# A change to a kernel

A Trainium2 kernel in Tile for eight cores. Each change is traced through the code before it is run; then its result is given, and at the end why.

## The inputs

From the reference program:

~~~python
kernel_name = 'mk_seq_postln_d1_jaxref_r4_4009cc'
~~~

The reference program's inputs, by name, type and shape, before any split over the cores:

~~~text
L0_attn_x: bfloat16 [2, 4096, 256]
L0_attn_sin: bfloat16 [1024, 16]
L0_attn_cos: bfloat16 [1024, 16]
L0_attn_decay: bfloat16 [16, 2, 1]
L0_attn_Wq: bfloat16 [256, 256]
L0_attn_Wv: bfloat16 [256, 256]
L0_attn_Wo: bfloat16 [256, 256]
L0_attn_Wg: bfloat16 [256, 256]
L0_attn_ln_g: bfloat16 [256]
L0_attn_ln_b: bfloat16 [256]
L0_ffn_gate_W: bfloat16 [256, 8]
L0_ffn_W1: bfloat16 [8, 256, 512]
L0_ffn_b1: bfloat16 [8, 512]
L0_ffn_W2: bfloat16 [8, 512, 256]
L0_ffn_b2: bfloat16 [8, 256]
~~~

## The kernel

This version passes the check below. Lines that stand in the diff are not repeated here, as marked.

~~~python
# ... lines 1 to 7 stand in the diff
I32 = mybir.dt.int32
U32 = mybir.dt.uint32
ACT = mybir.ActivationFunctionType
ALU = mybir.AluOpType
# ... lines 12 to 40 stand in the diff
        for k in range(3):
            s = r % 4 - 1 - k
# ... lines 43 to 48 stand in the diff
    nc = tc.nc
    V, S, G, T = nc.vector, nc.scalar, nc.gpsimd, nc.tensor
# ... lines 51 to 377 stand in the diff
~~~

## The check

Each version is built for the chip and then run in the instruction-level simulator with its race detector on. The run must end, and the outputs must be finite and agree with the reference within bounds. A version can fail by a data race, a semaphore race, a deadlock, NaN or inf, wrong values, a read of memory that it has not written, or a refusal by the build. The simulator fills memory that was never written with NaN and refuses most reads of bytes that still belong to an earlier tile. Tile gives a tile its slot at its first write; tiles of one tag take their slots in the order in which the code first writes them, while other ready work may be reordered; a deadlock over slots is found when the kernel is built.

## Change 1, to the kernel above

~~~diff
--- before.py
+++ after.py
@@ -1,7 +1,8 @@
 import numpy as np
 import ml_dtypes
 import concourse.bass as bass
-import concourse.tile as tile
+import concourse.libnrt as libnrt
+import concourse.replica_groups as rgroups
 from concourse import mybir
 F = mybir.dt.float32
 B = mybir.dt.bfloat16
@@ -12,29 +13,33 @@
 AX = mybir.AxisListType
 C = 56
 CP = 64
-NH = 2
-NB = 4
+CH = [2, 2, 2, 2]
 EPS = 1e-5
-K_ID, K_DG, K_OFF, K_TRI, K_ONE, K_HM, K_IO, K_E8, K_BIT, K_ONES, K_ID2 = 0, 128, 256, 384, 512, 513, 545, 609, 617, 624, 752
-K_N = 880
-def _consts():
-    t = np.zeros((128, K_N), np.float32)
-    t[:, K_ID:K_ID + 128] = np.eye(128)
-    t[:, K_DG:K_DG + 128] = np.eye(128) - 1.0 / 256
-    t[:, K_OFF:K_OFF + 128] = -1.0 / 256
+_A = [("id", 128), ("hm", 32), ("bit", 7), ("one", 1), ("e8", 8)]
+_B = [("dg", 128), ("off", 128), ("tri", 128), ("io", 64), ("id2", 128), ("dm", 256), ("lm", 1)]
+def _offsets(spec):
+    o, n = {}, 0
+    for k, w in spec:
+        o[k] = slice(n, n + w)
+        n += w
+    return o, n
+def _tables():
     p = np.arange(128)
-    t[:, K_TRI:K_TRI + 128] = (p[:, None] < p[None, :])
-    t[:, K_ONE] = 1.0 / 256
-    for j in range(2):
-        for h in range(16):
-            t[:, K_HM + j * 16 + h] = (j * 8 + p // 16 == h)
-    t[:, K_IO:K_IO + 64] = np.arange(64)[None]
-    t[:, K_E8:K_E8 + 8] = np.arange(8)[None]
-    for b in range(7):
-        t[:, K_BIT + b] = ((127 - p) >> b) & 1
-    t[:, K_ONES:K_ONES + 128] = 1.0
-    t[:, K_ID2:K_ID2 + 128] = 2 * np.eye(128)
-    return t.astype(ml_dtypes.bfloat16)
+    v = {
+        "id": np.eye(128),
+        "hm": np.stack([(j * 8 + p // 16)[:, None] == np.arange(16)[None] for j in range(2)], 1).reshape(128, 32),
+        "bit": np.stack([((127 - p) >> b) & 1 for b in range(7)], 1),
+        "one": np.full((128, 1), 1.0 / 256),
+        "e8": np.tile(np.arange(8), (128, 1)),
+        "dg": np.eye(128) - 1.0 / 256,
+        "off": np.full((128, 128), -1.0 / 256),
+        "tri": p[:, None] < p[None, :],
+        "io": np.tile(np.where(np.arange(64) < C, np.arange(64) + 1, 300), (128, 1)),
+        "id2": 2 * np.eye(128),
+        "dm": np.tile(np.array([[float(i < 16 and i % 8 == e) for i in range(32)] for e in range(8)]).reshape(1, 256), (128, 1)),
+        "lm": -((p % 32 >= 8) & (p % 32 < 16)).astype(np.float32)[:, None],
+    }
+    return [np.concatenate([np.asarray(v[k], np.float32) for k, _ in s], 1).astype(ml_dtypes.bfloat16) for s in (_A, _B)]
 def _carry_masks():
     m = np.zeros((8, 128, 3, 8), np.float32)
     for r in range(8):
@@ -43,6 +48,10 @@
             if s >= 0:
                 m[r, :, k, (r // 4) * 4 + s] = 1.0
     return m.reshape(8, 128 * 24)
+def _phys(arm, r):
+    return libnrt.logical_to_physical_core_id(arm.logical - arm.logical % 8 + r, arm.node_id_4)
+def _mask(arm, s, r):
+    return rgroups.get_dma_mask_from_physical(_phys(arm, s), _phys(arm, r))
 def input_shard_spec():
     return {"L0_attn_x": ("core_a", ("core_b", "hbm"), None)}
 def kernel(tc, ins, outs):
@@ -51,327 +60,409 @@
     x = ins["L0_attn_x"]
     out = outs[0]
     pid = nc.gpsimd.partition_id()
-    cst_d = nc.inline_tensor(_consts())
+    spid = nc.sync.partition_id()
+    ta, tb = _tables()
+    ca_d = nc.inline_tensor(ta)
+    cb_d = nc.inline_tensor(tb)
     msk_d = nc.inline_tensor(_carry_masks())
-    with tc.sbuf_pool(name="sb", bufs=1) as sb, tc.sbuf_pool(name="wk", bufs=2) as wk, \
+    (oa, na), (ob_, nb_) = _offsets(_A), _offsets(_B)
+    N8 = len(CH)
+    with tc.sbuf_pool(name="sb", bufs=1) as sb, tc.sbuf_pool(name="wk", bufs=3) as wk, \
             tc.psum_pool(name="ps", bufs=2) as ps:
+        eall = sb.tile([128, 8, 2], F, name="eall")
+        every = sb.tile([128, 8, 8 * 256], B, name="every")
         xt = sb.tile([128, 8, 256], B, name="xt")
-        cst = sb.tile([128, K_N], B, name="cst")
+        csa = sb.tile([128, na], B, name="csa")
+        csb = sb.tile([128, nb_], B, name="csb")
+        K = {k: csa[:, s] for k, s in oa.items()}
+        K.update({k: csb[:, s] for k, s in ob_.items()})
         dec = sb.tile([128, 32], B, name="dec")
+        wr = {n: sb.tile([128, 2, 256], B, name="r" + n) for n in ("Wv", "Wq", "Wg", "Wo")}
+        rows = sb.tile([36, 128], B, name="rows")
+        gw = sb.tile([128, 2, 8], B, name="gw")
+        b2b = sb.tile([128, 256], B, name="b2b")
+        cmask = sb.tile([128, 3, 8], F, name="cmask")
+        W1 = sb.tile([128, 8, 2, 512], B, name="W1")
+        W2 = sb.tile([128, 8, 4, 256], B, name="W2")
+        def wload(eng, n):
+            eng.dma_start(wr[n][:], ins["L0_attn_" + n][:].rearrange("(k p) d -> p k d", p=128))
         nc.sync.dma_start(dec[:], ins["L0_attn_decay"][:].rearrange("h a b -> (h a b)").unsqueeze(0).to_broadcast([128, 32]))
-        for hf in range(2):
-            nc.sync.dma_start(xt[:, hf * 4:hf * 4 + 4], x[0, hf * 512:hf * 512 + 512, :].rearrange("(b p) d -> p b d", p=128))
-        nc.scalar.dma_start(cst[:], cst_d[:])
-        wr = {}
-        for n in ("Wv", "Wq", "Wg", "Wo"):
-            wr[n] = sb.tile([128, 2, 256], B, name="r" + n)
-            nc.scalar.dma_start(wr[n][:], ins["L0_attn_" + n][:].rearrange("(k p) d -> p k d", p=128))
-        rows = sb.tile([36, 128], B, name="rows")
+        nc.scalar.dma_start(csa[:], ca_d[:])
+        nc.sync.dma_start(xt[:, 0:4], x[0, 0:512, :].rearrange("(b p) d -> p b d", p=128))
+        nc.scalar.dma_start(xt[:, 4:8], x[0, 512:1024, :].rearrange("(b p) d -> p b d", p=128))
+        wload(nc.sync, "Wv")
+        warm = sb.tile([128, 1], F, name="warm")
+        G.memset(warm[:], 0.0)
+        S.activation(warm[:], warm[:], ACT.Tanh)
+        wload(nc.scalar, "Wq")
+        wload(nc.sync, "Wg")
+        nc.scalar.dma_start(csb[:], cb_d[:])
+        wload(nc.sync, "Wo")
         nc.sync.dma_start(rows[0:32], ins["L0_ffn_b1"][:].rearrange("e (c p) -> (e c) p", p=128))
         nc.sync.dma_start(rows[32:34], ins["L0_attn_ln_g"][:].rearrange("(c p) -> c p", p=128))
         nc.sync.dma_start(rows[34:36], ins["L0_attn_ln_b"][:].rearrange("(c p) -> c p", p=128))
-        gw = sb.tile([128, 2, 8], B, name="gw")
         nc.sync.dma_start(gw[:], ins["L0_ffn_gate_W"][:].rearrange("(k p) e -> p k e", p=128))
-        b2r = sb.tile([128, 256], B, name="b2r")
-        G.memset(b2r[:], 0.0)
-        for b in range(NB):
-            nc.sync.dma_start(b2r[b * 32:b * 32 + 8], ins["L0_ffn_b2"][:])
-        cmask = sb.tile([128, 3, 8], F, name="cmask")
         G.dma_start(cmask[:].rearrange("p a b -> p (a b)"), msk_d[bass.ds(pid, 1), :].rearrange("o (p c) -> (o p) c", p=128))
-        W1 = sb.tile([128, 8, 2, 512], B, name="W1")
-        W2 = sb.tile([128, 8, 4, 256], B, name="W2")
-        for e in range(0, 8, 2):
-            for k in range(2):
-                nc.sync.dma_start(W1[:, e:e + 2, k], ins["L0_ffn_W1"][e:e + 2, k * 128:k * 128 + 128, :].rearrange("e p h -> p e h"))
-            nc.sync.dma_start(W2[:, e:e + 2], ins["L0_ffn_W2"][e:e + 2].rearrange("e (c p) d -> p e c d", p=128))
-        ident = cst[:, K_ID:K_ID + 128]
-        ones = cst[:, K_ONES:K_ONES + 128]
+        ident = K["id"]
         mh = sb.tile([128, 1], F, name="mh")
         G.memset(mh[:], -0.5)
         def rsq(o, v, shp):
             G.tensor_scalar(o, v, EPS, None, ALU.add)
             G.tensor_tensor(o, o, mh[:].to_broadcast(shp), ALU.pow)
-        lamr = sb.tile([128, 16], F, name="lamr")
-        V.tensor_copy(lamr[:], dec[:].rearrange("p (h a) -> p h a", a=2)[:, :, 1])
-        bitf = sb.tile([128, 7], F, name="bitf")
-        V.tensor_copy(bitf[:], cst[:, K_BIT:K_BIT + 7])
+        sq = sb.tile([128, 10, 16], F, name="sq")
+        V.tensor_copy(sq[:, 0], dec[:].rearrange("p (h a) -> p h a", a=2)[:, :, 1])
+        for b in range(9):
+            V.tensor_tensor(sq[:, b + 1], sq[:, b], sq[:, b], ALU.mult)
+        dd = sb.tile([128, 7, 16], F, name="dd")
+        V.scalar_tensor_tensor(dd[:], sq[:, 0:7], 1.0, K["bit"].unsqueeze(2).to_broadcast([128, 7, 16]), ALU.subtract, ALU.mult)
+        V.tensor_scalar(dd[:], dd[:], 1.0, None, ALU.add)
+        da = sb.tile([128, 3, 16], F, name="da")
+        V.tensor_tensor(da[:], dd[:, 0:3], dd[:, 3:6], ALU.mult)
+        V.tensor_tensor(dd[:, 0], da[:, 0], da[:, 1], ALU.mult)
+        V.tensor_tensor(dd[:, 1], da[:, 2], dd[:, 6], ALU.mult)
+        P = sb.tile([128, 8, 16], F, name="P")
+        V.tensor_tensor(P[:, 7], dd[:, 0], dd[:, 1], ALU.mult)
+        V.tensor_tensor(P[:, 6], P[:, 7], sq[:, 7], ALU.mult)
+        V.tensor_tensor(P[:, 4:6], P[:, 6:8], sq[:, 8].unsqueeze(1).to_broadcast([128, 2, 16]), ALU.mult)
+        V.tensor_tensor(P[:, 0:4], P[:, 4:8], sq[:, 9].unsqueeze(1).to_broadcast([128, 4, 16]), ALU.mult)
+        Pb = sb.tile([128, 8, 16], B, name="Pb")
+        V.tensor_copy(Pb[:], P[:])
         lamc = sb.tile([128, 2], F, name="lamc")
         tmp16 = sb.tile([128, 2, 16], F, name="tmp16")
-        hm = cst[:, K_HM:K_HM + 32].rearrange("p (j h) -> p j h", j=2)
-        V.tensor_tensor(tmp16[:], hm, lamr[:].unsqueeze(1).to_broadcast([128, 2, 16]), ALU.mult)
-        V.tensor_reduce(lamc[:], tmp16[:], AX.X, ALU.add)
-        P = sb.tile([128, 8, 16], F, name="P")
-        sq = [lamr]
-        for b in range(7):
-            t = wk.tile([128, 16], F, name="pt")
-            V.tensor_scalar(t[:], sq[b][:], 1.0, bitf[:, b:b + 1], ALU.subtract, ALU.mult)
-            if b == 0:
-                V.tensor_scalar(P[:, 7], t[:], 1.0, None, ALU.add)
+        hm = K["hm"].rearrange("p (j h) -> p j h", j=2)
+        def cp(eng, dst, src):
+            if eng is S:
+                S.copy(dst, src)
             else:
-                V.scalar_tensor_tensor(P[:, 7], t[:], 1.0, P[:, 7], ALU.add, ALU.mult)
-            n = sb.tile([128, 16], F, name="sq%d" % b)
-            V.tensor_tensor(n[:], sq[b][:], sq[b][:], ALU.mult)
-            sq.append(n)
-        for j in range(6, -1, -1):
-            V.tensor_tensor(P[:, j], P[:, j + 1], sq[7][:], ALU.mult)
-        Pb = sb.tile([128, 8, 16], B, name="Pb")
-        V.tensor_copy(Pb[:], P[:])
-        lk = sb.tile([128, 2], F, name="lk")
-        V.tensor_tensor(lk[:], lamc[:], lamc[:], ALU.mult)
-        for _ in range(9):
-            V.tensor_tensor(lk[:], lk[:], lk[:], ALU.mult)
-        coef = sb.tile([128, 2, 8], F, name="coef")
-        for j in range(2):
-            V.scalar_tensor_tensor(coef[:, j], cmask[:, 2], lk[:, j:j + 1], cmask[:, 1], ALU.mult, ALU.add)
-            V.scalar_tensor_tensor(coef[:, j], coef[:, j], lk[:, j:j + 1], cmask[:, 0], ALU.mult, ALU.add)
-        def transposes(dst, srcs, eng):
-            p = ps.tile([128, 4, 128], B, name="tp", bufs=2)
+                eng.tensor_copy(dst, src)
+        def transposes(dst, srcs, eng, tag):
+            p = ps.tile([128, 4, 128], B, name=tag)
             for i, s_ in enumerate(srcs):
                 T.transpose(p[:, i], s_, ident)
-            if eng is S:
-                S.copy(dst, p[:, 0:len(srcs)])
-            else:
-                eng.tensor_copy(dst, p[:, 0:len(srcs)])
+            cp(eng, dst, p[:, 0:len(srcs)])
         xT = sb.tile([128, 2, 1024], B, name="xT")
         wT = {}
         def wtrans(n, eng):
             wT[n] = sb.tile([128, 2, 256], B, name="t" + n)
             transposes(wT[n][:].rearrange("p k (c q) -> p k c q", q=128).rearrange("p k c q -> p (k c) q"),
-                       [wr[n][:, c, k * 128:k * 128 + 128] for k in range(2) for c in range(2)], eng)
-        for hf in range(2):
-            for k in range(2):
-                transposes(xT[:, k, hf * 512:hf * 512 + 512].rearrange("p (b q) -> p b q", q=128),
-                           [xt[:, hf * 4 + b, k * 128:k * 128 + 128] for b in range(4)], V if k else S)
-        wtrans("Wv", V)
-        zp = ps.tile([128, 2, 16], F, name="mm", bufs=4)
+                       [wr[n][:, c, k * 128:k * 128 + 128] for k in range(2) for c in range(2)], eng, "ph")
+        def xtrans(b0, eng, tag):
+            transposes(xT[:, :, b0 * 128:b0 * 128 + 256].rearrange("p k (b q) -> p k b q", q=128),
+                       [xt[:, b0 + b, k * 128:k * 128 + 128] for k in range(2) for b in range(2)], eng, tag)
+        def transposes2(b0, eng, tag):
+            p = ps.tile([128, 2, 2, 128], B, name=tag)
+            for k in range(2):
+                for b in range(2):
+                    T.transpose(p[:, k, b], xt[:, b0 + b, k * 128:k * 128 + 128], ident)
+            cp(eng, xT[:, :, b0 * 128:b0 * 128 + 256], p[:].rearrange("p k b q -> p k (b q)"))
+        wtrans("Wv", S)
+        zp = ps.tile([128, 2, 16], F, name="fa", bufs=3)
         for k in range(2):
             for j in range(8):
                 T.matmul(zp[:, k], xt[:, j, k * 128:k * 128 + 128], Pb[:, j], start=j == 0, stop=j == 7)
         zb = sb.tile([128, 2, 16], B, name="zb")
         V.tensor_copy(zb[:], zp[:])
-        ep = ps.tile([128, 2, 16], F, name="mm", bufs=4)
+        ep = ps.tile([128, 2, 16], F, name="fa", bufs=3)
         for j in range(2):
             for k in range(2):
                 T.matmul(ep[:, j], wT["Wv"][:, k, j * 128:j * 128 + 128], zb[:, k], start=k == 0, stop=k == 1)
         V.tensor_tensor(tmp16[:], ep[:], hm, ALU.mult)
         eloc = sb.tile([128, 2], F, name="eloc")
         V.tensor_reduce(eloc[:], tmp16[:], AX.X, ALU.add)
-        eall = sb.tile([128, 8, 2], F, name="eall")
-        with tc.collective(replica_groups=[list(range(8))], shared_outs=[eall[:]], sems=1) as cc:
+        with tc.collective(replica_groups=[list(range(8))], shared_outs=[eall[:], every[:]], sems=1 + N8) as cc:
             inc = cc.remote_dma_broadcast_einops(eall[:], eloc[:], remote_sem=cc.sems[0], repeat="R p f -> S p R f")
             cc.wait_inc(cc.sems[0], inc, acquire=[eall[:]])
-        ct = sb.tile([128, 2, 8], F, name="ct")
-        V.tensor_tensor(ct[:], eall[:].rearrange("p r j -> p j r"), coef[:], ALU.mult)
-        carry = sb.tile([128, 2], F, name="carry")
-        V.tensor_reduce(carry[:], ct[:], AX.X, ALU.add)
-        wtrans("Wq", S)
-        wtrans("Wg", V)
-        cols = sb.tile([128, 36], F, name="cols")
-        pc = ps.tile([128, 4, 128], B, name="tp", bufs=2)
-        T.transpose(pc[:, 0, 0:36], rows[:], ident[0:36, 0:36])
-        V.tensor_copy(cols[:], pc[:, 0, 0:36])
-        gb = sb.tile([128, 4], F, name="gb")
-        V.tensor_scalar(gb[:], cols[:, 32:36], 0.5, None, ALU.mult)
-        WoG = sb.tile([128, 2, 264], B, name="WoG")
-        WoB = sb.tile([128, 2, 264], B, name="WoB")
-        po = ps.tile([128, 4, 128], B, name="tp", bufs=2)
-        for k in range(2):
-            for c in range(2):
-                T.transpose(po[:, k * 2 + c], wr["Wo"][:, c, k * 128:k * 128 + 128], ident)
-        pg = ps.tile([128, 2, 8], F, name="mm", bufs=4)
-        for k in range(2):
-            for c in range(2):
-                T.matmul(pg[:, k], wr["Wo"][:, c, k * 128:k * 128 + 128], gw[:, c], start=c == 0, stop=c == 1)
-        for k in range(2):
-            for (w, o) in ((WoG, 0), (WoB, 2)):
-                sc = gb[:, o + k:o + k + 1]
-                V.tensor_scalar(w[:, k, 0:256], po[:, 2 * k:2 * k + 2].rearrange("p a b -> p (a b)"), sc, None, ALU.mult)
-                V.tensor_scalar(w[:, k, 256:264], pg[:, k], sc, None, ALU.mult)
-        Ig = sb.tile([128, 2, 264], B, name="Ig")
-        G.memset(Ig[:], 0.0)
-        for k in range(2):
-            G.tensor_copy(Ig[:, k, k * 128:k * 128 + 128], ident)
-            G.tensor_copy(Ig[:, k, 256:264], gw[:, k])
-        pe = ps.tile([128, 8], F, name="mm", bufs=4)
-        for k in range(2):
-            T.matmul(pe[:], ones, gw[:, k], start=k == 0, stop=k == 1)
-        gsum = sb.tile([128, 8], F, name="gsum")
-        V.tensor_copy(gsum[:], pe[:])
-        e8 = sb.tile([128, 8], F, name="e8")
-        V.tensor_copy(e8[:], cst[:, K_E8:K_E8 + 8])
-        st = sb.tile([128, 2, 1024], F, name="st")
-        every = sb.tile([128, NH, 8, NB * 256], B, name="every")
-        b1c = lambda e, c: cols[:, e * 4 + c:e * 4 + c + 1]
-        for hf in range(NH):
-            ts = slice(hf * 512, hf * 512 + 512)
-            y = wk.tile([128, 2, 512], B, name="y")
-            g2 = wk.tile([128, 2, 512], B, name="g2")
-            z1 = wk.tile([128, 2, 512], B, name="z1")
-            sy = wk.tile([128, 2, 512], B, name="sy")
+            V.tensor_copy(W1[:, 0, 0, 0:2], eloc[:])
+            for e in range(0, 8, 2):
+                for k in range(2):
+                    nc.sync.dma_start(W1[:, e:e + 2, k], ins["L0_ffn_W1"][e:e + 2, k * 128:k * 128 + 128, :].rearrange("e p h -> p e h"))
+                nc.sync.dma_start(W2[:, e:e + 2], ins["L0_ffn_W2"][e:e + 2].rearrange("e (c p) d -> p e c d", p=128))
+            transposes2(0, V, "py")
+            wtrans("Wq", S)
+            wtrans("Wg", S)
+            V.tensor_tensor(tmp16[:], hm, sq[:, 0].unsqueeze(1).to_broadcast([128, 2, 16]), ALU.mult)
+            V.tensor_reduce(lamc[:], tmp16[:], AX.X, ALU.add)
+            lk = sb.tile([128, 2], F, name="lk")
+            V.tensor_tensor(tmp16[:], hm, sq[:, 9].unsqueeze(1).to_broadcast([128, 2, 16]), ALU.mult)
+            V.tensor_reduce(lk[:], tmp16[:], AX.X, ALU.add)
+            V.tensor_tensor(lk[:], lk[:], lk[:], ALU.mult)
+            coef = sb.tile([128, 2, 8], F, name="coef")
             for j in range(2):
-                def proj(n):
-                    p = ps.tile([128, 512], F, name="mm", bufs=4)
+                V.scalar_tensor_tensor(coef[:, j], cmask[:, 2], lk[:, j:j + 1], cmask[:, 1], ALU.mult, ALU.add)
+                V.scalar_tensor_tensor(coef[:, j], coef[:, j], lk[:, j:j + 1], cmask[:, 0], ALU.mult, ALU.add)
+            ct = sb.tile([128, 2, 8], F, name="ct")
+            V.tensor_tensor(ct[:], eall[:].rearrange("p r j -> p j r"), coef[:], ALU.mult)
+            carry = sb.tile([128, 2], F, name="carry")
+            V.tensor_reduce(carry[:], ct[:], AX.X, ALU.add)
+            cols = sb.tile([128, 36], F, name="cols")
+            pc = ps.tile([128, 4, 128], B, name="py")
+            T.transpose(pc[:, 0, 0:36], rows[:], ident[0:36, 0:36])
+            V.tensor_copy(cols[:], pc[:, 0, 0:36])
+            gb = sb.tile([128, 4], F, name="gb")
+            V.tensor_scalar(gb[:], cols[:, 32:36], 0.5, None, ALU.mult)
+            nb1 = sb.tile([128, 32], F, name="nb1")
+            G.tensor_scalar(nb1[:], cols[:, 0:32], -1.0, None, ALU.mult)
+            WoG = sb.tile([128, 2, 264], B, name="WoG")
+            WoB = sb.tile([128, 2, 264], B, name="WoB")
+            po = ps.tile([128, 4, 128], B, name="ph")
+            for k in range(2):
+                for c in range(2):
+                    T.transpose(po[:, k * 2 + c], wr["Wo"][:, c, k * 128:k * 128 + 128], ident)
+            pg = ps.tile([128, 2, 8], F, name="py")
+            for k in range(2):
+                for c in range(2):
+                    T.matmul(pg[:, k], wr["Wo"][:, c, k * 128:k * 128 + 128], gw[:, c], start=c == 0, stop=c == 1)
+            for k in range(2):
+                for (w, o) in ((WoG, 0), (WoB, 2)):
+                    sc = gb[:, o + k:o + k + 1]
+                    src = po[:, 2 * k:2 * k + 2].rearrange("p a b -> p (a b)")
+                    if o == 0:
+                        S.activation(w[:, k, 0:256], src, ACT.Copy, scale=sc)
+                    else:
+                        V.tensor_scalar(w[:, k, 0:256], src, sc, None, ALU.mult)
+                    V.tensor_scalar(w[:, k, 256:264], pg[:, k], sc, None, ALU.mult)
+            Ig = sb.tile([128, 2, 264], B, name="Ig")
+            G.memset(Ig[:], 0.0)
+            for k in range(2):
+                G.tensor_copy(Ig[:, k, k * 128:k * 128 + 128], ident)
+                G.tensor_copy(Ig[:, k, 256:264], gw[:, k])
+            ones = sb.tile([128, 128], B, name="ones")
+            G.memset(ones[:], -1.0)
+            pe = ps.tile([128, 8], F, name="py")
+            for k in range(2):
+                T.matmul(pe[:], ones[:], gw[:, k], start=k == 0, stop=k == 1)
+            gsn = sb.tile([128, 8], F, name="gsn")
+            V.tensor_copy(gsn[:], pe[:])
+            e8 = sb.tile([128, 8], F, name="e8")
+            G.tensor_copy(e8[:], K["e8"])
+            b1m = sb.tile([128, 8, 4, 32], B, name="b1m")
+            for c in range(4):
+                G.tensor_tensor(b1m[:, :, c], K["dm"].rearrange("p (e i) -> p e i", e=8),
+                                cols[:, c:c + 29:4].unsqueeze(2).to_broadcast([128, 8, 32]), ALU.mult)
+            lmf = sb.tile([128, 1], F, name="lmf")
+            G.tensor_copy(lmf[:], K["lm"])
+            hTs = [sb.tile([128, 4, max(CH) * C + 8], B, name="hT%d" % i) for i in range(4)]
+            for h in hTs:
+                G.memset(h[:], 0.0)
+            st = sb.tile([128, 2, 1024], F, name="st")
+            D = [dict() for _ in CH]
+            first = [sum(CH[:i]) for i in range(N8)]
+            def bias2():
+                pb2 = ps.tile([128, 256], F, name="py")
+                for e in range(8):
+                    for c in range(4):
+                        T.matmul(pb2[c * 32:c * 32 + 32], b1m[:, e, c], W2[:, e, c], start=e == 0, stop=e == 7)
+                bh = sb.tile([128, 256], B, name="bh")
+                V.tensor_copy(bh[:], pb2[:])
+                V.scalar_tensor_tensor(b2b[:], bh[:], lmf[:], pb2[:], ALU.mult, ALU.add)
+                nc.sync.dma_start(b2b[16:24], ins["L0_ffn_b2"][:])
+            def front(ci):
+                d = D[ci]
+                NB, b0 = CH[ci], first[ci]
+                n = NB * 128
+                ts = slice(b0 * 128, b0 * 128 + n)
+                if ci:
+                    transposes2(b0, S if ci % 2 else V, "fa")
+                def proj(w):
+                    p = ps.tile([128, 2, n], F, name="fa", bufs=3)
+                    for j in range(2):
+                        for k in range(2):
+                            T.matmul(p[:, j], wT[w][:, k, j * 128:j * 128 + 128], xT[:, k, ts], start=k == 0, stop=k == 1)
+                    return p
+                y = wk.tile([128, 2, n], B, name="y")
+                g2 = wk.tile([128, 2, n], B, name="g2")
+                z1 = wk.tile([128, 2, n], B, name="z1")
+                sy = wk.tile([128, 2, n], B, name="sy")
+                pgt = proj("Wg")
+                th = wk.tile([128, 2, n], B, name="th")
+                S.activation(th[:], pgt[:], ACT.Tanh, scale=0.5)
+                V.scalar_tensor_tensor(g2[:], th[:], 1.0, pgt[:], ALU.add, ALU.mult)
+                pv = proj("Wv")
+                for j in range(2):
+                    ini = carry[:, j:j + 1] if ci == 0 else st[:, j, b0 * 128 - 1:b0 * 128]
+                    V.tensor_tensor_scan(st[:, j, ts], lamc[:, j:j + 1].to_broadcast([128, n]), pv[:, j], ini, ALU.mult, ALU.add)
+                pq = proj("Wq")
+                V.tensor_tensor(y[:], pq[:], st[:, :, ts], ALU.mult)
+                pcn = ps.tile([128, 2, n], F, name="fa", bufs=3)
+                for j in range(2):
                     for k in range(2):
-                        T.matmul(p[:], wT[n][:, k, j * 128:j * 128 + 128], xT[:, k, ts], start=k == 0, stop=k == 1)
-                    return p
-                pv = proj("Wv")
-                ini = carry[:, j:j + 1] if hf == 0 else st[:, j, hf * 512 - 1:hf * 512]
-                V.tensor_tensor_scan(st[:, j, ts], lamc[:, j:j + 1].to_broadcast([128, 512]), pv[:], ini, ALU.mult, ALU.add)
-                pq = proj("Wq")
-                V.tensor_tensor(y[:, j], pq[:], st[:, j, ts], ALU.mult)
-                pgt = proj("Wg")
-                th = wk.tile([128, 512], B, name="th")
-                S.activation(th[:], pgt[:], ACT.Tanh, scale=0.5)
-                V.scalar_tensor_tensor(g2[:, j], th[:], 1.0, pgt[:], ALU.add, ALU.mult)
-            for j in range(2):
-                pcn = ps.tile([128, 512], F, name="mm", bufs=4)
-                for k in range(2):
-                    T.matmul(pcn[:], cst[:, K_DG:K_DG + 128] if k == j else cst[:, K_OFF:K_OFF + 128], y[:, k], start=k == 0, stop=k == 1)
-                S.activation(sy[:, j], pcn[:], ACT.Square)
-                V.tensor_tensor(z1[:, j], pcn[:], g2[:, j], ALU.mult)
-            pst = ps.tile([128, NB], F, name="sm", bufs=1)
-            for b in range(NB):
-                for j in range(2):
-                    T.matmul(pst[:, b:b + 1], sy[:, j, b * 128:b * 128 + 128], cst[:, K_ONE:K_ONE + 1], start=j == 0, stop=j == 1)
-            ry = wk.tile([128, NB], F, name="ry")
-            V.tensor_copy(ry[:], pst[:])
-            rsq(ry[:], ry[:], [128, NB])
-            r = wk.tile([128, NB, 264], F, name="r")
-            mv = wk.tile([128, NB, 2], F, name="mv")
-            for b in range(NB):
-                bs = slice(b * 128, b * 128 + 128)
-                pa = ps.tile([128, 264], F, name="mm", bufs=4)
-                for j in range(2):
-                    T.matmul(pa[:], z1[:, j, bs], WoG[:, j], start=j == 0, stop=j == 1)
-                pb = ps.tile([128, 264], F, name="mm", bufs=4)
-                for j in range(2):
-                    T.matmul(pb[:], g2[:, j, bs], WoB[:, j], start=j == 0, stop=False)
-                for j in range(2):
-                    T.matmul(pb[:], xT[:, j, hf * 512 + b * 128:hf * 512 + b * 128 + 128], Ig[:, j], start=False, stop=j == 1)
-                cx = wk.tile([128, 264], F, name="cx")
-                S.copy(cx[:], pb[:])
-                V.scalar_tensor_tensor(r[:, b], pa[:], ry[:, b:b + 1], cx[:], ALU.mult, ALU.add)
-                bst = wk.tile([128, V.BN_STATS_DIM], F, name="bst")
-                V.bn_stats(bst[:], r[:, b, 0:256])
-                V.bn_aggr(mv[:, b], bst[:])
-            r1 = wk.tile([128, NB], F, name="r1")
-            rsq(r1[:], mv[:, :, 1], [128, NB])
-            nm = wk.tile([128, NB], F, name="nm")
-            V.scalar_tensor_tensor(nm[:], mv[:, :, 0], -1.0, r1[:], ALU.mult, ALU.mult)
-            x1 = wk.tile([128, NB, 256], B, name="x1")
-            for b in range(NB):
-                S.activation(x1[:, b], r[:, b, 0:256], ACT.Identity, bias=nm[:, b:b + 1], scale=r1[:, b:b + 1])
-            lg = wk.tile([128, NB, 8], F, name="lg")
-            lt = wk.tile([128, NB, 8], F, name="lt")
-            bc8 = lambda a: a.unsqueeze(2).to_broadcast([128, NB, 8])
-            V.tensor_tensor(lg[:], r[:, :, 256:264], bc8(r1[:]), ALU.mult)
-            V.tensor_tensor(lt[:], gsum[:].unsqueeze(1).to_broadcast([128, NB, 8]), bc8(nm[:]), ALU.mult)
-            V.tensor_tensor(lg[:], lg[:], lt[:], ALU.add)
-            m8 = wk.tile([128, NB, 8], F, name="m8")
-            i8 = wk.tile([128, NB, 8], U32, name="i8")
-            for b in range(NB):
-                V.max_with_indices(m8[:, b], i8[:, b], lg[:, b])
-            ix = wk.tile([128, NB, 2], F, name="ix")
-            V.tensor_copy(ix[:], i8[:, :, 0:2])
-            d8 = wk.tile([128, NB, 8], F, name="d8")
-            V.tensor_tensor(d8[:], m8[:], m8[:, :, 0:1].to_broadcast([128, NB, 8]), ALU.subtract)
-            ex = wk.tile([128, NB, 8], F, name="ex")
-            S.activation(ex[:], d8[:], ACT.Exp)
-            Z = wk.tile([128, NB], F, name="Z")
-            V.tensor_reduce(Z[:], ex[:], AX.X, ALU.add)
-            den = wk.tile([128, NB], F, name="den")
-            V.scalar_tensor_tensor(den[:], Z[:], 1e-8, ex[:, :, 0], ALU.mult, ALU.add)
-            V.tensor_tensor(den[:], den[:], ex[:, :, 1], ALU.add)
-            w1 = wk.tile([128, NB], F, name="w1")
-            V.reciprocal(w1[:], den[:])
-            w2 = wk.tile([128, NB], F, name="w2")
-            V.tensor_tensor(w2[:], w1[:], ex[:, :, 1], ALU.mult)
-            eb = e8[:].unsqueeze(1).to_broadcast([128, NB, 8])
-            M1 = wk.tile([128, NB, 8], F, name="M1")
-            M2 = wk.tile([128, NB, 8], F, name="M2")
-            V.tensor_tensor(M1[:], eb, ix[:, :, 0:1].to_broadcast([128, NB, 8]), ALU.is_equal)
-            V.tensor_tensor(M2[:], eb, ix[:, :, 1:2].to_broadcast([128, NB, 8]), ALU.is_equal)
-            mk = wk.tile([128, NB, 8], B, name="mk")
-            V.tensor_tensor(mk[:], M1[:], M2[:], ALU.add)
-            cw = wk.tile([128, NB, 8], F, name="cw")
-            V.tensor_tensor(M1[:], M1[:], bc8(w1[:]), ALU.mult)
-            V.tensor_tensor(M2[:], M2[:], bc8(w2[:]), ALU.mult)
-            V.tensor_tensor(cw[:], M1[:], M2[:], ALU.add)
-            cwb = wk.tile([128, NB, 32], B, name="cwb")
-            V.memset(cwb[:], 0.0)
-            V.tensor_copy(cwb[:, :, 0:8], cw[:])
-            prk = ps.tile([128, NB, 8], F, name="sm", bufs=1)
-            T.matmul(prk[:].rearrange("p a b -> p (a b)"), cst[:, K_TRI:K_TRI + 128], mk[:].rearrange("p a b -> p (a b)"), start=True, stop=True)
-            rk = wk.tile([128, NB, 8], F, name="rk")
-            V.scalar_tensor_tensor(rk[:], prk[:], 1.0, mk[:], ALU.add, ALU.mult)
-            rkb = wk.tile([128, NB, 8], B, name="rkb")
-            V.tensor_scalar(rkb[:], rk[:], 1.0, None, ALU.subtract)
-            pct = ps.tile([128, 128], B, name="sm", bufs=1)
-            T.transpose(pct[:], cwb[:].rearrange("p a b -> p (a b)"), ident)
-            cwT = wk.tile([128, 128], B, name="cwT")
-            V.tensor_copy(cwT[:], pct[:])
-            Sw = wk.tile([128, NB, 8, CP], B, name="Sw")
-            XS = [wk.tile([128, 8, NB, C], B, name="XS%d" % k) for k in range(2)]
-            io = cst[:, K_IO:K_IO + CP].unsqueeze(1).to_broadcast([128, 8, CP])
-            ST = wk.tile([128, NB, 4, 128], B, name="ST")
-            for b in range(NB):
-                Sd = wk.tile([128, 8, CP], B, name="Sd")
-                V.tensor_tensor(Sd[:], io, rkb[:, b].unsqueeze(2).to_broadcast([128, 8, CP]), ALU.is_equal)
-                G.tensor_tensor(Sw[:, b], Sd[:], cw[:, b].unsqueeze(2).to_broadcast([128, 8, CP]), ALU.mult)
-                for k in range(2):
-                    px = ps.tile([128, 8, C], F, name="mm", bufs=4)
-                    T.matmul(px[:], x1[:, b, k * 128:k * 128 + 128], Sd[:, :, 0:C], start=True, stop=True)
-                    if k == 0:
-                        V.tensor_copy(XS[k][:, :, b], px[:])
-                    else:
-                        S.copy(XS[k][:, :, b], px[:])
-                transposes(ST[:, b], [Sw[:, b, 2 * q:2 * q + 2].rearrange("p a b -> p (a b)") for q in range(4)], V if b % 2 else S)
-            ye = wk.tile([128, 4, NB, 256], B, name="ye")
-            for q in range(4):
-                hts = []
-                for i in range(2):
-                    e = 2 * q + i
-                    hT = wk.tile([128, 4, NB * C + 8], B, name="hT", bufs=4)
-                    G.memset(hT[:, :, NB * C:], 0.0)
-                    for c in range(4):
-                        ph = ps.tile([128, NB * C], F, name="mm", bufs=4)
-                        for k in range(2):
-                            T.matmul(ph[:], W1[:, e, k, c * 128:c * 128 + 128], XS[k][:, e].rearrange("p a b -> p (a b)"), start=k == 0, stop=k == 1)
-                        if c % 2:
-                            S.activation(hT[:, c, 0:NB * C], ph[:], ACT.Relu, bias=b1c(e, c))
-                        else:
-                            V.tensor_scalar(hT[:, c, 0:NB * C], ph[:], b1c(e, c), 0.0, ALU.add, ALU.max)
-                    hts.append(hT)
-                for b2 in range(2):
-                    py = ps.tile([128, 2, 256], F, name="py", bufs=1)
-                    for bb in range(2):
-                        b = b2 * 2 + bb
+                        T.matmul(pcn[:, j], K["dg"] if k == j else K["off"], y[:, k], start=k == 0, stop=k == 1)
+                S.activation(sy[:], pcn[:], ACT.Square)
+                V.tensor_tensor(z1[:], pcn[:], g2[:], ALU.mult)
+                pst = ps.tile([128, NB], F, name="fa", bufs=3)
+                for b in range(NB):
+                    for j in range(2):
+                        T.matmul(pst[:, b:b + 1], sy[:, j, b * 128:b * 128 + 128], K["one"], start=j == 0, stop=j == 1)
+                ry = wk.tile([128, NB], F, name="ry")
+                V.tensor_copy(ry[:], pst[:])
+                rsq(ry[:], ry[:], [128, NB])
+                r = wk.tile([128, NB, 264], F, name="r")
+                mv = wk.tile([128, NB, 2], F, name="mv")
+                lg = wk.tile([128, NB, 8], F, name="lg")
+                for b in range(NB):
+                    bs = slice(b * 128, b * 128 + 128)
+                    pb = ps.tile([128, 264], F, name="fa", bufs=3)
+                    for j in range(2):
+                        T.matmul(pb[:], g2[:, j, bs], WoB[:, j], start=j == 0, stop=False)
+                    for j in range(2):
+                        T.matmul(pb[:], xT[:, j, (b0 + b) * 128:(b0 + b) * 128 + 128], Ig[:, j], start=False, stop=j == 1)
+                    cx = wk.tile([128, 264], F, name="cx")
+                    S.copy(cx[:], pb[:])
+                    pa = ps.tile([128, 264], F, name="fa", bufs=3)
+                    for j in range(2):
+                        T.matmul(pa[:], z1[:, j, bs], WoG[:, j], start=j == 0, stop=j == 1)
+                    V.scalar_tensor_tensor(r[:, b], pa[:], ry[:, b:b + 1], cx[:], ALU.mult, ALU.add)
+                    bst = wk.tile([128, V.BN_STATS_DIM], F, name="bst")
+                    V.bn_stats(bst[:], r[:, b, 0:256])
+                    V.bn_aggr(mv[:, b], bst[:])
+                    V.scalar_tensor_tensor(lg[:, b], gsn[:], mv[:, b, 0:1], r[:, b, 256:264], ALU.mult, ALU.add)
+                r1 = wk.tile([128, NB], F, name="r1")
+                rsq(r1[:], mv[:, :, 1], [128, NB])
+                m8 = wk.tile([128, NB, 8], F, name="m8")
+                i8 = wk.tile([128, NB, 8], U32, name="i8")
+                for b in range(NB):
+                    V.max_with_indices(m8[:, b], i8[:, b], lg[:, b])
+                ix = wk.tile([128, NB, 2], F, name="ix")
+                V.tensor_copy(ix[:], i8[:, :, 0:2])
+                M = wk.tile([128, NB, 2, 8], F, name="M")
+                V.tensor_tensor(M[:], e8[:].unsqueeze(1).unsqueeze(1).to_broadcast([128, NB, 2, 8]),
+                                ix[:].unsqueeze(3).to_broadcast([128, NB, 2, 8]), ALU.is_equal)
+                mk = wk.tile([128, NB, 8], B, name="mk")
+                V.tensor_tensor(mk[:], M[:, :, 0], M[:, :, 1], ALU.add)
+                prk = ps.tile([128, NB, 8], F, name="fa", bufs=3)
+                T.matmul(prk[:].rearrange("p a b -> p (a b)"), K["tri"], mk[:].rearrange("p a b -> p (a b)"), start=True, stop=True)
+                rkb = wk.tile([128, NB, 8], B, name="rkb")
+                V.scalar_tensor_tensor(rkb[:], prk[:], 1.0, mk[:], ALU.add, ALU.mult)
+                nm = wk.tile([128, NB], F, name="nm")
+                V.scalar_tensor_tensor(nm[:], mv[:, :, 0], -1.0, r1[:], ALU.mult, ALU.mult)
+                x1 = wk.tile([128, NB, 256], B, name="x1")
+                for b in range(NB):
+                    S.activation(x1[:, b], r[:, b, 0:256], ACT.Identity, bias=nm[:, b:b + 1], scale=r1[:, b:b + 1])
+                bc8 = lambda a: a.unsqueeze(2).to_broadcast([128, NB, 8])
+                d8 = wk.tile([128, NB, 8], F, name="d8")
+                V.tensor_tensor(d8[:], m8[:], m8[:, :, 0:1].to_broadcast([128, NB, 8]), ALU.subtract)
+                V.tensor_tensor(d8[:], d8[:], bc8(r1[:]), ALU.mult)
+                ex = wk.tile([128, NB, 8], F, name="ex")
+                S.activation(ex[:], d8[:], ACT.Exp)
+                Z = wk.tile([128, NB], F, name="Z")
+                V.tensor_reduce(Z[:], ex[:], AX.X, ALU.add)
+                den = wk.tile([128, NB], F, name="den")
+                V.scalar_tensor_tensor(den[:], Z[:], 1e-8, ex[:, :, 0], ALU.mult, ALU.add)
+                V.tensor_tensor(den[:], den[:], ex[:, :, 1], ALU.add)
+                V.reciprocal(den[:], den[:])
+                w12 = wk.tile([128, NB, 2], F, name="w12")
+                V.tensor_tensor(w12[:], ex[:, :, 0:2], den[:].unsqueeze(2).to_broadcast([128, NB, 2]), ALU.mult)
+                V.tensor_tensor(M[:], M[:], w12[:].unsqueeze(3).to_broadcast([128, NB, 2, 8]), ALU.mult)
+                cw = wk.tile([128, NB, 8], F, name="cw")
+                V.tensor_tensor(cw[:], M[:, :, 0], M[:, :, 1], ALU.add)
+                Sw = wk.tile([128, NB, 8, CP], B, name="Sw")
+                XS = [wk.tile([128, 8, NB, C], B, name="XS%d" % k) for k in range(2)]
+                io = K["io"].unsqueeze(1).to_broadcast([128, 8, CP])
+                ST = wk.tile([128, NB, 4, 128], B, name="ST")
+                for b in range(NB):
+                    Sd = wk.tile([128, 8, CP], B, name="Sd")
+                    V.tensor_tensor(Sd[:], io, rkb[:, b].unsqueeze(2).to_broadcast([128, 8, CP]), ALU.is_equal)
+                    for k in range(2):
+                        px = ps.tile([128, 8, C], F, name="fa", bufs=3)
+                        T.matmul(px[:], x1[:, b, k * 128:k * 128 + 128], Sd[:, :, 0:C], start=True, stop=True)
+                        cp(S if k else V, XS[k][:, :, b], px[:])
+                    G.tensor_tensor(Sw[:, b], Sd[:], cw[:, b].unsqueeze(2).to_broadcast([128, 8, CP]), ALU.mult)
+                cwb = wk.tile([128, NB, 16, 8], B, name="cwb")
+                G.tensor_copy(cwb[:], cw[:].unsqueeze(2).to_broadcast([128, NB, 16, 8]))
+                d.update(x1=x1, XS=XS, Sw=Sw, cwb=cwb, ST=ST)
+            def scatter(ci):
+                d = D[ci]
+                NB = CH[ci]
+                for b in range(NB):
+                    transposes(d["ST"][:, b], [d["Sw"][:, b, 2 * q:2 * q + 2].rearrange("p a b -> p (a b)") for q in range(4)], S, "fa")
+                pct = ps.tile([128, NB, 128], B, name="fa", bufs=3)
+                for b in range(NB):
+                    T.transpose(pct[:, b], d["cwb"][:, b].rearrange("p a b -> p (a b)"), ident)
+                d["cwT"] = wk.tile([128, NB, 128], B, name="cwT")
+                S.copy(d["cwT"][:], pct[:])
+            def experts(ci):
+                d = D[ci]
+                NB = CH[ci]
+                ye = wk.tile([128, 4, NB, 256], B, name="ye")
+                d["ye"] = ye
+                w = NB * C
+                def second(q):
+                    py = ps.tile([128, NB, 256], F, name="py")
+                    for b in range(NB):
                         for c in range(4):
                             for i in range(2):
-                                T.matmul(py[i * 64:i * 64 + 64, bb], hts[i][:, c, b * C:b * C + 64], W2[:, 2 * q + i, c], start=c == 0, stop=c == 3)
-                    if b2:
-                        S.copy(ye[:, q, b2 * 2:b2 * 2 + 2], py[:])
+                                T.matmul(py[i * 64:i * 64 + 64, b], hTs[(2 * q + i) % 4][:, c, b * C:b * C + 64], W2[:, 2 * q + i, c], start=c == 0, stop=c == 3)
+                    S.copy(ye[:, q], py[:])
+                for q in range(4):
+                    for i in range(2):
+                        e = 2 * q + i
+                        hT = hTs[e % 4]
+                        ph = ps.tile([128, 4, w], F, name="ph")
+                        for c in range(4):
+                            for k in range(2):
+                                T.matmul(ph[:, c], W1[:, e, k, c * 128:c * 128 + 128], d["XS"][k][:, e].rearrange("p a b -> p (a b)"), start=k == 0, stop=k == 1)
+                        V.tensor_tensor(hT[:, :, 0:w], ph[:], nb1[:, e * 4:e * 4 + 4].unsqueeze(2).to_broadcast([128, 4, w]), ALU.max)
+                    if q:
+                        second(q - 1)
+                second(3)
+            def combine(ci):
+                d = D[ci]
+                NB, b0 = CH[ci], first[ci]
+                ob = wk.tile([128, NB, 256], B, name="ob")
+                d["ob"] = ob
+                mv2 = wk.tile([128, NB, 2], F, name="mv2")
+                po2 = ps.tile([128, NB, 256], F, name="po", bufs=1)
+                for b in range(NB):
+                    T.matmul(po2[:, b], K["id2"], d["x1"][:, b], start=True, stop=False)
+                    T.matmul(po2[:, b], d["cwT"][:, b], b2b[:], start=False, stop=False)
+                    for q in range(4):
+                        T.matmul(po2[:, b], d["ST"][:, b, q], d["ye"][:, q, b], start=False, stop=q == 3)
+                    bst = wk.tile([128, V.BN_STATS_DIM], F, name="bst2")
+                    V.bn_stats(bst[:], po2[:, b])
+                    V.bn_aggr(mv2[:, b], bst[:])
+                r2 = wk.tile([128, NB], F, name="r2")
+                rsq(r2[:], mv2[:, :, 1], [128, NB])
+                for b in range(NB):
+                    V.tensor_scalar(ob[:, b], po2[:, b], mv2[:, b, 0:1], r2[:, b:b + 1], ALU.subtract, ALU.mult)
+            def send(ci):
+                d = D[ci]
+                NB, b0 = CH[ci], first[ci]
+                ob = d["ob"]
+                cs = slice(b0 * 256, (b0 + NB) * 256)
+                sem = cc.sems[1 + ci]
+                for arm in tc.SwitchCoreId([mybir.EngineType.Pool], n=128):
+                    rk_ = arm.logical % 8
+                    if rk_:
+                        a = libnrt.CoreAddress.from_physical(_phys(arm, 0))
+                        cc.remote_dma(every[:, rk_, cs], ob[:].rearrange("p a b -> p (a b)"), remote_sem=sem,
+                                      pid=a.pnc, routing_id=a.rid, dma_engine_mask=_mask(arm, rk_, 0))
                     else:
-                        V.tensor_copy(ye[:, q, b2 * 2:b2 * 2 + 2], py[:])
-            ob = wk.tile([128, NB, 256], B, name="ob")
-            mv2 = wk.tile([128, NB, 2], F, name="mv2")
-            for b in range(NB):
-                po2 = ps.tile([128, 256], F, name="mm", bufs=4)
-                T.matmul(po2[:], cst[:, K_ID2:K_ID2 + 128], x1[:, b], start=True, stop=False)
-                T.matmul(po2[:], cwT[b * 32:b * 32 + 32, :], b2r[b * 32:b * 32 + 32, :], start=False, stop=False)
-                for q in range(4):
-                    T.matmul(po2[:], ST[:, b, q], ye[:, q, b], start=False, stop=q == 3)
-                bst = wk.tile([128, V.BN_STATS_DIM], F, name="bst")
-                V.bn_stats(bst[:], po2[:])
-                V.bn_aggr(mv2[:, b], bst[:])
-                r2 = wk.tile([128, 1], F, name="r2")
-                rsq(r2[:], mv2[:, b, 1:2], [128, 1])
-                V.tensor_scalar(ob[:, b], po2[:], mv2[:, b, 0:1], r2[:], ALU.subtract, ALU.mult)
-            ev = every[:, hf]
-            with tc.collective(replica_groups=[list(range(8))], shared_outs=[ev], sems=1) as cc:
-                inc = cc.remote_dma_broadcast_einops(ev, ob[:].rearrange("p a b -> p (a b)"), remote_sem=cc.sems[0], repeat="R p f -> S p R f")
-                cc.wait_inc(cc.sems[0], inc, acquire=[ev])
-            for r_ in range(8):
-                t0 = (r_ % 4) * 1024 + hf * 512
-                nc.sync.dma_start(out[r_ // 4, t0:t0 + 512, :].rearrange("(b p) d -> p b d", p=128),
-                                  every[:, hf, r_].rearrange("p (b d) -> p b d", d=256))
+                        cc.wait_entry_barrier(synchronizes=[])
+                        tot = sum(bin(_mask(arm, s, 0)).count("1") for s in range(1, 8))
+                        cc.wait_inc(sem, tot, acquire=[every[:, :, cs]])
+                with tc.If(spid == 0):
+                    for r_ in range(8):
+                        t0 = (r_ % 4) * 1024 + b0 * 128
+                        src = every[:, r_, cs].rearrange("p (b d) -> p b d", d=256) if r_ else ob[:]
+                        nc.sync.dma_start(out[r_ // 4, t0:t0 + NB * 128, :].rearrange("(b p) d -> p b d", p=128), src)
+            front(0)
+            front(1)
+            scatter(0)
+            bias2()
+            experts(0)
+            front(2)
+            scatter(1)
+            combine(0)
+            experts(1)
+            front(3)
+            scatter(2)
+            send(0)
+            combine(1)
+            experts(2)
+            scatter(3)
+            send(1)
+            combine(2)
+            experts(3)
+            send(2)
+            combine(3)
+            send(3)
~~~

### Trace

1. Hunk pass.
   - Imports: `libnrt` and `rgroups` come in, `tile` goes.
   - Constants: one table becomes two, `_A` (176 columns) and `_B` (833). `io` becomes 1..56 then 300; `dm` and `lm` are new.
   - Helpers: `_phys` and `_mask` are new.
   - Kernel: two halves of four blocks become four chunks of two (`CH`). Pool `wk` goes to three slots. PSUM tags are now `fa`, `py`, `ph`, `po`.
   - One collective with `sems=1 + N8` = 5 wraps everything after `eloc`. `every` is indexed [rank, chunk columns].
   - Bias b1 moves out of the hidden layer into `b2b`. The output is gathered to rank 0, stored under `tc.If(spid == 0)`.

2. Decay powers. `sq[:, b]` is lambda^(2^b), b = 0..9. `dd` is (sq-1)*bit+1 for seven bits. The tree gives d0d3, d1d4, d2d5, then d0d3d1d4 and d2d5d6, so `P[:, 7]` holds all seven factors. `P[:, 6]` = P7*lambda^128; `P[:, 4:6]` = `P[:, 6:8]`*lambda^256; `P[:, 0:4]` = `P[:, 4:8]`*lambda^512. That is the old recurrence. `lk` selects lambda^512 and squares once: 1024, and the old code's ten squarings also give 1024.

3. Are ranks still right? `rkb` = (prk+1)*mk, so an unselected token has 0 and the first selected one has 1. `io` starts at 1, so 0 matches nothing. Columns 56..63 hold 300, which bf16 represents exactly, and no rank up to 128 equals it. `Sd` and `Sw` are therefore zero in columns 56..63.

4. Does moving b1 keep the hidden layer? `nb1` = -b1 and `hT` = max(ph, -b1), which is relu(ph+b1) - b1. The missing term is cw * (b1 @ W2).
   - `b1m[:, e, c]` has b1 chunk column `c + 4e` in positions i with i < 16, i%8 == e; the slice `c:c+29:4` has eight entries.
   - `pb2` row c*32+i is the chunk-c product for expert i%8, zero for i = 16..31.
   - `bh*lm + pb2` leaves rows 0..7 as the value, rows 8..15 as the rounding residual, rows 16..31 zero. The DMA then fills rows 16..23 with b2 once.
   - `cwb` repeats cw sixteen times, so `cwT` row g*8+e is cw of expert e. The 128-row product gives b1@W2 plus b2 for each chosen expert. The algebra holds, and every row of `b2b` is written before the matmul.

5. Logits. `ones` is -1, so `gsn` is minus the gate column sum and `lg` = r_gate - mean*sum. The positive factor `r1` is left out before the maximum and applied to `d8`. Order and softmax agree with the old form.

6. `hTs` bounds: width 2*56+8 = 120. Block 0 reads 0..63, block 1 reads 56..119. Columns 112..119 come from the memset and are never overwritten since w = 112. Reuse: q=0 writes 0,1; q=1 writes 2,3; `second(0)` reads 0,1; q=2 rewrites 0,1 after that. Tile orders this write after the reads; the last, `second(3)`, reads 2,3.

7. PSUM space: `fa` 3, `py` 2, `ph` 2, `po` 1, eight banks. Largest tiles: projection 2*256*4 = 2048 bytes, `ph` 4*112*4 = 1792, `py` 2*256*4 = 2048. Each is one bank. A question remains: `transposes` and `transposes2` create `fa` without `bufs=3` while the pool default is 2. Whether a later smaller count is refused or ignored is builder behaviour not printed here; nothing printed shows a refusal.

8. Accumulation flags. The Trainium skill's PSUM page says that a starting matmul clears written-bits over the bank for the quadrants it writes. In `proj`, j=0 finishes before j=1 starts. In `second`, i=0 and i=1 interleave but use partitions 0..63 and 64..127, separate quadrants. `pb2` uses one quadrant per c, interleaved over e, each started at e == 0. In `po2`, block 0 stops before block 1 starts. No open group is cleared. `bn_stats` of block 0 beside PE writes of block 1 in the same bank is kept apart by Tile's bank tracking.

9. Slots of `wk`, three each, four chunks. Fourth `x1` is in `front(3)`; chunk 0's last reader is `combine(0)`, earlier in order. Fourth `ST` is in `scatter(3)`, also after `combine(0)`. Fourth `ye` is in `experts(3)`, after `combine(0)`. Fourth `ob` is in `combine(3)`; its first owner's reader is `send(0)`, earlier. PSUM `fa` tiles in `front` are each drained before two more are taken. No slot cycle appears.

10. SBUF: `every` stays 32 KiB, W1 and W2 are 16 KiB each, the rest of `sb` about 40 KiB, `wk` about 25 KiB times 3. The total is near 180 KiB, well below about 208.

11. Operand legality. GpSimd operands (`nb1`, `b1m`, `lmf`, `cwb`, `rsq`) all lie in SBUF. VectorE forms with two tensors have at most one in PSUM: `hT` (ph, nb1), `b2b` (bh, pb2), `r` (pa, cx). `g2` takes th and pgt. PSUM writes come from TensorE alone. The scaled `ACT.Copy` uses a per-partition scale, which the ScalarE page allows as a pointer.

12. W1 guard: `V.tensor_copy(W1[:, 0, 0, 0:2], eloc[:])` is followed by a DMA over those bytes, in write-after-write order, and only holds the load back. The values read later are the DMA's.

13. Remote sends. Could rank r write rank 0's `every` too early? Each core's sends come after its chunk is computed from `carry`, which needs `eall` from all eight cores, so rank 0 has entered the collective and `every` has no earlier user. Destinations are `every[:, rk_, cs]`, disjoint by rank and chunk; each chunk has its own semaphore `cc.sems[1 + ci]`, waited once. Rank 0 waits for the sum of mask popcounts for s = 1..7, and senders use the same `_mask(arm, rk_, 0)`. Whether each set bit gives exactly one increment is library behaviour not printed; the code is consistent with it.

14. Hang? Rank 0's Pool blocks in `wait_inc` for chunk ci, delaying its own `rsq`. The other ranks need nothing from rank 0 after `eall`, so they advance and the wait ends.

15. Stores. On rank 0, ranks 1..7 come from `every`, acquired in arm 0, and rank 0's block from `ob`; rank 0's unwritten slot of `every` is not read. Rows `(r_%4)*1024 + b0*128` with 256 rows, b0 = 0,2,4,6, cover 1024. Ranks 1..7 leave `out` unwritten. If the check reads their copies, NaN appears; the printed text does not say which copy is compared.

16. Weighing. Arithmetic, slots, banks and flags close. Open matters are the unstated `fa` count, the increment rule, and the output on one core; none shows a fault in the printed lines. The riskiest new access is the remote write into `every[:, rk_, cs]`, closed by `cc.wait_inc(sem, tot, acquire=[every[:, :, cs]])` before the store. The forecast is a pass, with the unwritten outputs of other ranks as the main alternative.

Verdict before the run: it passes the check (chance of passing: 69 in 100).

### Result

The version was refused by the build.

~~~text
AssertionError: In a pool, same tags must have the same bufs, align_bytes and offset, but bufs 2 != 3 or align_bytes 32 != 32 or offset None != None for fa
~~~

## Trying a fix

Step 7 found it: `transposes` and `transposes2` request `name=tag` with no `bufs`, so under `fa` they get the default of `ps`, 2, against `bufs=3` in `front` and at `zp`. Alignments and offsets agree. The helpers must give 3 for `fa` and 2 for `ph` and `py`.

~~~diff
--- before.py
+++ after.py
@@ -137,5 +137,5 @@
                 eng.tensor_copy(dst, src)
         def transposes(dst, srcs, eng, tag):
-            p = ps.tile([128, 4, 128], B, name=tag)
+            p = ps.tile([128, 4, 128], B, name=tag, bufs=3 if tag == "fa" else 2)
             for i, s_ in enumerate(srcs):
                 T.transpose(p[:, i], s_, ident)
@@ -151,5 +151,5 @@
                        [xt[:, b0 + b, k * 128:k * 128 + 128] for k in range(2) for b in range(2)], eng, tag)
         def transposes2(b0, eng, tag):
-            p = ps.tile([128, 2, 2, 128], B, name=tag)
+            p = ps.tile([128, 2, 2, 128], B, name=tag, bufs=3 if tag == "fa" else 2)
             for k in range(2):
                 for b in range(2):
~~~

Every `fa` tile now asks for three slots, while `py` and `ph` keep two and `po` one, so PSUM holds 3 + 2 + 2 + 1 = 8 banks, exactly its size. No data flow changes. The build stopped before scheduling, so a slot cycle, or a fault in the sends with their engine masks and counts, may still be hidden. The traced orders show none, and a pass is more likely. Chance of passing: 82 in 100.

The patched version passed the check.

The pass confirms that the disagreement over `fa` was what stopped the build and that the check finds no second fault; the patched version was not run on a chip. The patch cures the fault and gives up neither an overlap nor a part of the change. Neither hunk was tested alone. Passing the count from each call that names "fa" would serve as well.

## Why change 1 failed

The deciding rule is that all tiles of one tag in a pool must resolve to one `bufs`, because a tag shares one set of slots; the build's assertion states it. A tile that names no count takes the pool's. Before the change, the helper `transposes` drew only from `tp` and wrote its count in full, so it could not disagree with `mm`.

On a chip. The build refuses this version, so no program exists and nothing reaches a chip.

The trace in hindsight. Step 7 reached the exact place, then set it down as builder behaviour with "nothing printed shows a refusal", and step 16 counted it among open matters that show no fault. The bank sum in step 7 already assumed a single count for `fa`.

The code before the change gave a hint: its shared PSUM tags repeat their count at each site, `mm` with `bufs=4`, `sm` with `bufs=1`, and its helper writes `name="tp", bufs=2` in full.

Step 14 is also wrong. `cc.wait_inc(sem, tot, acquire=[every[:, :, cs]])` does not block Pool on rank 0; it declares a count, and this core's later accesses of `every[:, :, cs]` wait for it.

To carry over. When a change gives a tile helper its tag as an argument, list every tag it is called with and compare the `bufs` it yields, pool default included, with each other `tile()` call of that tag in the pool.
